# A change to a kernel

A Trainium2 kernel in Tile for eight cores. Each change is traced through the code before it is run; then its result is given, and at the end why.

## The inputs

From the reference program:

~~~python
kernel_name = 'mk_flamingo_gated_d2_seqx_r8_3512eb'
~~~

The reference program's inputs, by name, type and shape, before any split over the cores:

~~~text
x: bfloat16 [16, 128, 128]
ctx_1024: bfloat16 [16, 128, 128]
g_xattn: bfloat16 [2]
g_ffn: bfloat16 [2]
L0_xattn_w_q: bfloat16 [128, 128]
L0_xattn_b_q: bfloat16 [128]
L0_xattn_w_k: bfloat16 [128, 128]
L0_xattn_b_k: bfloat16 [128]
L0_xattn_w_v: bfloat16 [128, 128]
L0_xattn_b_v: bfloat16 [128]
L0_xattn_w_o: bfloat16 [128, 128]
L0_xattn_b_o: bfloat16 [128]
L0_ffn_gate_w: bfloat16 [128, 64]
L0_ffn_shared_gate_w: bfloat16 [128, 1]
L0_ffn_shared_gate_up_w: bfloat16 [128, 512]
L0_ffn_shared_down_w: bfloat16 [256, 128]
L0_ffn_expert_gate_up_w: bfloat16 [64, 128, 128]
L0_ffn_expert_down_w: bfloat16 [64, 64, 128]
L1_xattn_Wq: bfloat16 [128, 128]
L1_xattn_bq: bfloat16 [128]
L1_xattn_Wk: bfloat16 [128, 128]
L1_xattn_bk: bfloat16 [128]
L1_xattn_Wv: bfloat16 [128, 128]
L1_xattn_bv: bfloat16 [128]
L1_xattn_Wo: bfloat16 [128, 128]
L1_xattn_bo: bfloat16 [128]
L1_ffn_W: bfloat16 [128, 128]
L1_ffn_b: bfloat16 [128]
L1_ffn_V_r: bfloat16 [128, 32]
L1_ffn_C: bfloat16 [128, 32]
~~~

## The kernel

This version passes the check below.

~~~python
import numpy as np
import ml_dtypes
import concourse.bass as bass
import concourse.tile as tile
from concourse import mybir
BF = mybir.dt.bfloat16
F32 = mybir.dt.float32
U32 = mybir.dt.uint32
AF = mybir.ActivationFunctionType
ALU = mybir.AluOpType
AX = mybir.AxisListType
EPS = 1e-5
CS = float(1.0 / np.sqrt(8.0))
B3 = ("core_a", "core_b", "hbm")
def input_shard_spec():
    return {"x": (B3, None, None), "ctx_1024": (B3, None, None)}
def _consts():
    ident = np.eye(128, dtype=np.float32)
    upper = np.triu(np.ones((128, 128), np.float32))
    ones = np.ones((128, 128), np.float32)
    head = (np.arange(128)[:, None] // 16 == np.arange(8)[None, :]).astype(np.float32)
    return np.concatenate([ident, upper, ones, head], axis=1)
def kernel(tc, ins, outs):
    nc = tc.nc
    out = outs[0]
    mm = nc.tensor.matmul
    pools = []
    def pool(cm):
        pools.append(cm)
        return cm.__enter__()
    const = pool(tc.sbuf_pool(name="const", bufs=1))
    work = pool(tc.sbuf_pool(name="work", bufs=2))
    psum = pool(tc.psum_pool(name="psum", bufs=2))
    def ps(shape, dt, tag, name):
        return psum.tile(shape, dt, tag=tag, bufs={"s": 2, "t": 2, "m": 4}[tag], name=name)
    cf = _consts()
    consts_d = nc.inline_tensor(cf.astype(ml_dtypes.bfloat16), name="k_consts")
    rank_np = -(np.arange(8)[None, :] < np.arange(8)[:, None]).astype(np.float32)
    rank_d = nc.inline_tensor(rank_np, name="k_rank")
    def load(eng, name, shape, src):
        t = const.tile(shape, BF, name=name)
        eng.dma_start(out=t[:], in_=src)
        return t
    x = load(nc.sync, "x", [128, 2, 128], ins["x"].rearrange("b s d -> s b d"))
    cst = load(nc.scalar, "cst", [128, cf.shape[1]], consts_d[:])
    ctxt = load(nc.sync, "ctxt", [128, 2, 128], ins["ctx_1024"].rearrange("b s d -> s b d"))
    ident = cst[:, 0:128]
    upper_ones = cst[:, 128:384]
    headm = cst[:, 384:392]
    names = [dict(zip("qkvo", ("w_q", "w_k", "w_v", "w_o"))), dict(zip("qkvo", ("Wq", "Wk", "Wv", "Wo")))]
    bnames = [dict(zip("qkvo", ("b_q", "b_k", "b_v", "b_o"))), dict(zip("qkvo", ("bq", "bk", "bv", "bo")))]
    W = {}
    rows = {}
    brow = const.tile([1, 4, 128], BF, name="brow")
    def loadw(eng, n, l):
        W[n, l] = load(eng, f"w{n}{l}", [128, 128], ins[f"L{l}_xattn_{names[l][n]}"][:, :])
    def loadb(eng, n, l):
        src = ins[f"L{l}_xattn_{bnames[l][n]}"][:]
        if n in "qk":
            k = "qk".index(n) + 2 * l
            eng.dma_start(out=brow[:, k, :], in_=src.unsqueeze(0))
            rows[n, l] = brow[:, k, :]
        else:
            rows[n, l] = load(eng, f"b{n}{l}", [128, 128], src.partition_broadcast(128))
    loadw(nc.scalar, "k", 0)
    loadb(nc.sync, "k", 0)
    loadw(nc.sync, "q", 0)
    loadb(nc.sync, "q", 0)
    gt = const.tile([128, 4], BF, name="gt")
    nc.sync.dma_start(out=gt[:, 0:2], in_=ins["g_xattn"][:].partition_broadcast(128))
    loadw(nc.sync, "v", 0)
    loadb(nc.sync, "v", 0)
    nc.sync.dma_start(out=gt[:, 2:4], in_=ins["g_ffn"][:].partition_broadcast(128))
    loadw(nc.sync, "o", 0)
    loadb(nc.sync, "o", 0)
    wg = const.tile([128, 65], BF, name="wg")
    nc.sync.dma_start(out=wg[:, 0:64], in_=ins["L0_ffn_gate_w"][:, :])
    nc.sync.dma_start(out=wg[:, 64:65], in_=ins["L0_ffn_shared_gate_w"][:, :])
    wgu = const.tile([128, 2, 64, 64], BF, name="wgu")
    def load_gu(c):
        for k2 in range(2):
            nc.sync.dma_start(
                out=wgu[:, k2, 16 * c : 16 * c + 16, :],
                in_=ins["L0_ffn_expert_gate_up_w"][16 * c : 16 * c + 16, :, 64 * k2 : 64 * k2 + 64].rearrange(
                    "e h f -> h e f"
                ),
            )
    for n in "kq":
        loadw(nc.sync, n, 1)
        loadb(nc.sync, n, 1)
    wsgu = load(nc.sync, "wsgu", [128, 512], ins["L0_ffn_shared_gate_up_w"][:, :])
    load_gu(0)
    load_gu(1)
    wsd = load(nc.sync, "wsd", [128, 2, 128], ins["L0_ffn_shared_down_w"].rearrange("(c p) h -> p c h", p=128))
    pid = nc.sync.partition_id()
    rmask = const.tile([64, 8], F32, name="rmask")
    nc.sync.dma_start(out=rmask[:], in_=rank_d[bass.ds(pid, 1), :].flatten().partition_broadcast(64))
    load_gu(2)
    for n in "vo":
        loadw(nc.sync, n, 1)
        loadb(nc.sync, n, 1)
    load_gu(3)
    wd = const.tile([128, 16, 2, 128], BF, name="wd")
    wdv = ins["L0_ffn_expert_down_w"].rearrange("(q e) (i r) h -> (e i) q (r h)", e=4, r=2)
    for c in range(2):
        nc.sync.dma_start(
            out=wd[:, 8 * c : 8 * c + 8].rearrange("p q r h -> p q (r h)"), in_=wdv[:, 8 * c : 8 * c + 8, :]
        )
    wf = load(nc.sync, "wf", [128, 128], ins["L1_ffn_W"][:, :])
    vr = load(nc.sync, "vr", [128, 32], ins["L1_ffn_V_r"][:, :])
    cr = load(nc.sync, "cr", [128, 32], ins["L1_ffn_C"][:, :])
    bf = load(nc.sync, "bf", [128, 128], ins["L1_ffn_b"][:].partition_broadcast(128))
    def ct(shape, dt, name):
        return const.tile(shape, dt, name=name)
    mhalf = ct([128, 2], F32, "mhalf")
    wpad = [ct([128, 2, 2, 8, 16], BF, f"wpad{l}") for l in range(2)]
    bpad = [ct([128, 2, 2, 8, 16], BF, f"bpad{l}") for l in range(2)]
    mpad = ct([128, 2, 2, 8, 16], BF, "mpad")
    v1 = [ct([128, 2, 16, 9], BF, f"v1_{l}") for l in range(2)]
    onesb = ct([128, 256], BF, "onesb")
    headm32 = ct([128, 8], F32, "headm32")
    identf = ct([128, 128], F32, "identf")
    wgf = ct([128, 65], F32, "wgf")
    tg = ct([128, 4], F32, "tg")
    tgbo = [ct([128, 128], F32, f"tgbo{l}") for l in range(2)]
    tgbf = ct([128, 128], F32, "tgbf")
    xp = ct([128, 2, 128], F32, "xp")
    x1 = ct([128, 2, 128], F32, "x1")
    x2 = ct([128, 2, 128], F32, "x2")
    x2p = ct([128, 2, 128], F32, "x2p")
    x3 = ct([128, 2, 128], F32, "x3")
    ctxT = ct([128, 256], BF, "ctxT")
    qT = [ct([128, 2, 2, 128], BF, f"qT{l}") for l in range(2)]
    kTm = [ct([128, 8, 2, 256], BF, f"kTm{l}") for l in range(2)]
    kTp = [ct([128, 2, 256], BF, f"kTp{l}") for l in range(2)]
    vec, act, pl_ = nc.vector, nc.scalar, nc.gpsimd
    wz = ct([128, 512], BF, "wz")
    def zero(t):
        vec.memset(t[:].rearrange("p b g i d -> p (b g i d)").bitcast(U32), 0)
    def warm(n):
        for _ in range(n):
            pd = ps([128, 512], F32, "t", "pd")
            mm(pd[:], wz[:, 0:128], wz[:], start=True, stop=True)
    def stats(xt, mv, ve, name):
        st = work.tile([128, 6], F32, tag="st", bufs=4, name=f"st_{name}")
        vec.bn_stats(st[:], xt)
        vec.bn_aggr(mv, st[:])
        if ve is not None:
            vec.tensor_scalar(ve, mv[:, 1:2], EPS, None, ALU.add)
    def stat_tiles(name):
        return ct([128, 2, 2], F32, f"mv_{name}"), ct([128, 2], F32, f"ve_{name}"), ct([128, 2], F32, f"rs_{name}")
    def power(rs, ve, n):
        pl_.tensor_tensor(rs, ve, mhalf[:, 0:n], ALU.pow)
    def normed(xt, mv, rs, dt, name):
        xn = work.tile([128, 128], dt, tag=f"xn{'b' if dt == BF else 'f'}", bufs=4, name=f"xn_{name}")
        vec.tensor_scalar(xn[:], xt, mv[:, 0:1], rs, ALU.subtract, ALU.mult)
        return xn
    def tr(dst, src, tag="m", eng=None):
        pt = ps([src.shape[-1], 128], BF, tag, "pt")
        nc.tensor.transpose(pt[:], src, ident)
        if eng is vec:
            vec.tensor_copy(dst, pt[:])
        else:
            act.copy(dst, pt[:])
    def pad_row(l, n, eng):
        f = eng.copy if eng is act else eng.tensor_copy
        a = "qk".index(n)
        f(bpad[l][0:1, a, :, :, 0:8], rows[n, l].rearrange("p (g i d) -> p g i d", g=2, i=8))
    def pad_w(n):
        vec.tensor_copy(
            wpad[0][:, "qk".index(n), :, :, 0:8], W[n, 0][:].rearrange("p (g i d) -> p g i d", g=2, i=8)
        )
    def k_proj(l, g):
        pk = ps([128, 256], F32, "m", "pk")
        mm(pk[:], wpad[l][:, 1, g].rearrange("p i d -> p (i d)"), ctxT[:], start=True, stop=False)
        mm(pk[:], bpad[l][:, 1, g].rearrange("p i d -> p (i d)"), onesb[:], start=False, stop=True)
        return pk
    def v_proj(l, b):
        pv = ps([128, 16, 8], F32, "m", "pv")
        mm(pv[:], ctxT[:, 128 * b : 128 * b + 128], W["v", l][:], start=True, stop=True)
        vec.tensor_tensor(
            v1[l][:, b, :, 0:8], pv[:], rows["v", l][:].rearrange("p (h d) -> p h d", d=8), ALU.add
        )
    def q_proj(l, b, xn):
        xnT = work.tile([128, 128], BF, tag="xnT", bufs=2, name="xnT")
        tr(xnT[:], xn[:])
        for g in range(2):
            pq = ps([128, 128], F32, "m", "pq")
            mm(pq[:], wpad[l][:, 0, g].rearrange("p i d -> p (i d)"), xnT[:], start=True, stop=False)
            mm(pq[:], bpad[l][:, 0, g].rearrange("p i d -> p (i d)"), onesb[:, 0:128], start=False, stop=True)
            act.mul(qT[l][:, b, g, :], pq[:], CS)
    units = [(0, 0), (0, 1), (1, 0), (1, 1)]
    class Attn:
        def __init__(self, l, xres, xo):
            self.l, self.xres, self.xo = l, xres, xo
            self.po, self.qm, self.pT, self.sm, self.st = {}, {}, {}, {}, {}
        def S(self, k):
            b, g = units[k // 2]
            hh = k % 2
            sm = ps([128, 4, 128], F32, "s", "sm")
            mm(
                sm[:],
                qT[self.l][:, b, g, :],
                kTm[self.l][:, 4 * hh : 4 * hh + 4, g, 128 * b : 128 * b + 128],
                start=True,
                stop=True,
            )
            self.sm[k] = sm
        def X(self, k):
            b, g = units[k // 2]
            hh = k % 2
            vec.tensor_reduce(mpad[:, b, g, 4 * hh : 4 * hh + 4, 8:9], self.sm[k][:], AX.X, ALU.max, negate=True)
        def M(self, u):
            b, g = units[u]
            pq = ps([128, 128], F32, "m", "pqm")
            mm(pq[:], ident, qT[self.l][:, b, g, :], start=True, stop=False)
            mm(pq[:], mpad[:, b, g].rearrange("p i d -> p (i d)"), ident, start=False, stop=True)
            self.pq = pq
        def Q(self, u):
            self.qm[u] = work.tile([128, 128], BF, tag="qm", bufs=3, name="qm")
            act.copy(self.qm[u][:], self.pq[:])
        def T(self, k):
            b, g = units[k // 2]
            st = ps([128, 4, 128], F32, "t", "st")
            for i in range(4):
                mm(
                    st[:, i, :],
                    kTm[self.l][:, 4 * (k % 2) + i, g, 128 * b : 128 * b + 128],
                    self.qm[k // 2][:],
                    start=True,
                    stop=True,
                )
            self.st[k] = st
        def E(self, k):
            self.pT[k] = work.tile([128, 4, 128], BF, tag="pT", bufs=3, name="pT")
            act.activation(self.pT[k][:], self.st[k][:], AF.Exp)
        def A(self, k):
            b, g = units[k // 2]
            if b not in self.po:
                self.po[b] = ps([128, 16, 9], F32, "m", f"po{b}")
            for i in range(4):
                h = 8 * g + 4 * (k % 2) + i
                mm(self.po[b][:, h, :], self.pT[k][:, i, :], v1[self.l][:, b, h, :], start=True, stop=True)
        def F(self, b):
            po = self.po[b]
            rc = work.tile([128, 16, 1], F32, tag="rc", name="rc")
            vec.reciprocal(rc[:], po[:, :, 8:9])
            self.on = work.tile([128, 16, 8], BF, tag="on", name="on")
            vec.tensor_tensor(self.on[:], po[:, :, 0:8], rc[:].to_broadcast([128, 16, 8]), ALU.mult)
        def G(self, b):
            oT = work.tile([128, 128], BF, tag="oT", name="oT")
            tr(oT[:], self.on[:].rearrange("p h d -> p (h d)"))
            self.pw = ps([128, 128], F32, "m", "pw")
            mm(self.pw[:], oT[:], W["o", self.l][:], start=True, stop=True)
        def R(self, b):
            l = self.l
            vec.scalar_tensor_tensor(self.xo[b], self.pw[:], tg[:, l : l + 1], self.xres[b], ALU.mult, ALU.add)
        def run(self, steps, extra=None):
            for step in steps.split():
                if step[0].islower():
                    extra[step]()
                else:
                    getattr(self, step[0])(int(step[1]))
    PIPE = (
        "S2 X2 M0 Q0 S3 X3 S4 X4 T0 E0 T1 M1 Q1 E1 S5 X5 S6 X6 A0 T2 E2 M2 Q2 S7 X7 A1 T3 E3 A2 T4 E4 M3 Q3 A3 F0 "
        "T5 E5 A4 T6 E6 G0 A5 T7 R0 E7"
    )
    E = mybir.EngineType
    order = tc.manual_schedule(engines={E.PE, E.DVE, E.Activation, E.Pool})
    order.__enter__()
    pl_.memset(mhalf[:], -0.5)
    pl_.memset(onesb[:], 1.0)
    pl_.memset(v1[0][:], 1.0)
    vec.memset(wz[:].bitcast(U32), 0)
    zero(wpad[0])
    zero(bpad[0])
    vec.memset(bpad[0][0:1, 1, :, :, 8:9], 1.0)
    zero(mpad)
    vec.tensor_copy(headm32[:], headm)
    warm(6)
    for b in range(2):
        tr(ctxT[:, 128 * b : 128 * b + 128], ctxt[:, b, :])
    mva, vea, rsa = stat_tiles("a0")
    stats(x[:, 0, :], mva[:, 0], None, "a00")
    stats(x[:, 1, :], mva[:, 1], None, "a01")
    vec.tensor_scalar(vea[:], mva[:, :, 1], EPS, None, ALU.add)
    power(rsa[:], vea[:], 2)
    pad_w("k")
    pad_row(0, "k", act)
    warm(1)
    pk = [k_proj(0, g) for g in range(2)]
    pad_row(0, "q", act)
    for g in range(2):
        act.copy(kTp[0][:, g, :], pk[g][:])
    pad_w("q")
    xn = {0: normed(x[:, 0, :], mva[:, 0], rsa[:, 0:1], BF, "a00")}
    warm(2)
    def mask0(i, g, eng=None):
        if eng is act:
            act.mul(kTm[0][:, i, g, :], kTp[0][:, g, :], headm32[:, i : i + 1])
        else:
            vec.tensor_scalar(kTm[0][:, i, g, :], kTp[0][:, g, :], headm32[:, i : i + 1], None, ALU.mult)
    for i in range(4):
        mask0(i, 0)
    q_proj(0, 0, xn[0])
    at0 = Attn(0, [xp[:, b, :] for b in range(2)], [x1[:, b, :] for b in range(2)])
    at0.run("S0")
    for i in range(4, 8):
        mask0(i, 0)
    at0.run("S1 X0")
    xn[1] = normed(x[:, 1, :], mva[:, 1], rsa[:, 1:2], BF, "a01")
    for i in range(4):
        mask0(i, 1, act)
    at0.run("X1")
    warm(1)
    for i in range(4, 8):
        mask0(i, 1)
    at0.run(PIPE.split(" S4")[0])
    q_proj(0, 1, xn[1])
    act.activation(tg[:], gt[:], AF.Tanh)
    for b in range(2):
        v_proj(0, b)
    pl_.tensor_scalar(tgbo[0][:], rows["o", 0][:], tg[:, 0:1], None, ALU.mult)
    pl_.tensor_tensor(xp[:], x[:], tgbo[0][:].unsqueeze(1).to_broadcast([128, 2, 128]), ALU.add)
    pl_.tensor_copy(identf[:], ident)
    pl_.tensor_copy(wgf[:], wg[:])
    pl_.memset(wpad[1][:], 0.0)
    pl_.memset(bpad[1][:], 0.0)
    pl_.memset(bpad[1][0:1, 1, :, :, 8:9], 1.0)
    pl_.memset(v1[1][:], 1.0)
    pl_.memset(kTm[1][:, 0:4], 0.0)
    pl_.memset(kTm[1][:, 4:8], 0.0)
    pad_row(1, "k", pl_)
    pad_row(1, "q", pl_)
    at0.run("S4" + PIPE.split(" S4")[1])
    cnts = ct([64, 8, 1], F32, "cnts")
    of = ct([128, 2, 128], BF, "of")
    every = ct([128, 2, 8, 128], BF, "every")
    hiT = ct([128, 256], BF, "hiT")
    xfT = ct([128, 256], F32, "xfT")
    mask = ct([128, 2, 64], BF, "mask")
    WT = ct([64, 256], BF, "WT")
    t8 = ct([128, 2, 8], F32, "t8")
    nm = ct([128, 2], F32, "nm")
    ex = ct([128, 2, 64], F32, "ex")
    mvf, vef, rsf = stat_tiles("f")
    xf = {}
    pf = {}
    pl = ps([128, 2, 65], F32, "m", "pl")
    def r_stat(b):
        stats(x1[:, b, :], mvf[:, b], vef[:, b : b + 1], f"f{b}")
        power(rsf[:, b : b + 1], vef[:, b : b + 1], 1)
    def r_norm(b):
        xf[b] = normed(x1[:, b, :], mvf[:, b], rsf[:, b : b + 1], F32, f"f{b}")
        pf[b] = ps([128, 128], F32, "s", "pxf")
        nc.tensor.transpose(pf[b][:], xf[b][:], identf[:])
        act.copy(xfT[:, 128 * b : 128 * b + 128], pf[b][:])
    def r_logit(b):
        mm(pl[:, b, :], xfT[:, 128 * b : 128 * b + 128], wgf[:], start=True, stop=True)
    def r_hi(b):
        vec.tensor_copy(hiT[:, 128 * b : 128 * b + 128], xfT[:, 128 * b : 128 * b + 128])
    def r_top(b):
        vec.max(t8[:, b, :], pl[:, b, 0:64])
        rep = work.tile([128, 64], F32, tag="rep", name="rep")
        vec.match_replace(rep[:], t8[:, b, :], pl[:, b, 0:64], -3.0e38)
        vec.tensor_tensor(mask[:, b, :], rep[:], pl[:, b, 0:64], ALU.not_equal)
        vec.tensor_scalar(nm[:, b : b + 1], t8[:, b, 0:1], -1.0, None, ALU.mult)
        act.activation(ex[:, b, :], pl[:, b, 0:64], AF.Exp, bias=nm[:, b : b + 1])
    def w1T(n):
        pt = ps([128, 128], BF, "t", "ptw")
        nc.tensor.transpose(pt[:], W[n, 1][:], ident)
        if n in "kq":
            act.copy(wpad[1][:, "qk".index(n), :, :, 0:8], pt[:].rearrange("p (g i d) -> p g i d", g=2, i=8))
        else:
            t = ct([128, 128], BF, f"wT{n}")
            act.copy(t[:], pt[:])
            W[n, 1] = t
    def mask1(i):
        nc.sync.dma_start(out=kTm[1][16 * i : 16 * i + 16, i], in_=kTp[1][16 * i : 16 * i + 16])
    w1T("k")
    w1T("q")
    r_stat(0)
    at0.run("A6 A7 F1")
    r_norm(0)
    at0.G(1)
    r_logit(0)
    at0.R(1)
    r_stat(1)
    for g in range(2):
        pk = k_proj(1, g)
        act.copy(kTp[1][:, g, :], pk[:])
    for i in range(8):
        mask1(i)
    r_hi(0)
    r_top(0)
    warm(3)
    r_norm(1)
    r_logit(1)
    r_hi(1)
    r_top(1)
    thz = ct([128, 2, 1], F32, "thz")
    act.activation(thz[:], pl[:, :, 64:65], AF.Tanh, scale=0.5)
    dumm = ct([128, 2], F32, "dumm")
    act.activation(dumm[:, 0:1], thz[:, 0, :], AF.Silu)
    pl_.tensor_scalar(tgbo[1][:], rows["o", 1][:], tg[:, 1:2], None, ALU.mult)
    pp = ps([64, 256], F32, "m", "pp")
    mm(pp[:], mask[:, 0, :], upper_ones, start=True, stop=False)
    mm(pp[:, 128:256], mask[:, 1, :], upper_ones[:, 0:128], start=False, stop=True)
    mycnt = ct([64, 1], F32, "mycnt")
    posT = ct([64, 256], F32, "posT")
    em = ct([128, 2, 64], F32, "em")
    sm8 = ct([128, 2], F32, "sm8")
    rc8 = ct([128, 2], F32, "rc8")
    sg0 = ct([128, 2], F32, "sg0")
    sg = ct([128, 2], F32, "sg")
    pre = ct([64, 8], F32, "pre")
    thr0 = ct([64, 1], F32, "thr0")
    thr = ct([64, 1], F32, "thr")
    WL = ct([64, 256], BF, "WL")
    wbc = ct([128, 16, 256], BF, "wbc")
    wl_d = nc.dram_tensor("wl_scratch", [64, 256], BF)
    vec.tensor_copy(mycnt[:], pp[:, 255:256])
    with tc.collective(replica_groups=[list(range(8))], shared_outs=[cnts[:]], sems=1) as cc:
        (recv,) = cc.sems
        n = cc.remote_dma_broadcast_einops(cnts[:], mycnt[:], remote_sem=recv, repeat="R p f -> S p R f")
        cc.wait_inc(recv, n, acquire=[cnts[:]])
    hb = ct([128, 16, 2, 256], BF, "hb")
    hw = ct([128, 16, 2, 256], BF, "hw")
    gv = wgu[:].rearrange("p a (q e) (f r) -> p a q r (e f)", e=4, r=2)
    py = [ps([128, 128], F32, "m", f"py{b}") for b in range(2)]
    ash = ct([128, 2, 256], BF, "ash")
    xsh = ct([128, 2, 128], F32, "xsh")
    gu = {}
    def mm_gate(q):
        pg = ps([128, 2, 256], F32, "s", "pg")
        pu = ps([128, 2, 256], F32, "t", "pu")
        for r in range(2):
            w = wsgu[:, 128 * r : 128 * r + 128] if q < 0 else gv[:, 0, q, r]
            mm(pg[:, r, :], w, hiT[:], start=True, stop=True)
        for r in range(2):
            w = wsgu[:, 256 + 128 * r : 384 + 128 * r] if q < 0 else gv[:, 1, q, r]
            mm(pu[:, r, :], w, hiT[:], start=True, stop=True)
        gu[q] = [pg, pu]
    def silu(q):
        sl_ = work.tile([128, 2, 256], BF, tag="sil", bufs=3, name="sil")
        act.activation(sl_[:], gu[q][0][:], AF.Silu)
        if q % 2 == 1 and 0 < q < 14:
            us = work.tile([128, 2, 256], BF, tag="us", bufs=3, name="us")
            act.copy(us[:], gu[q][1][:])
            gu[q][1] = us
        gu[q][0] = sl_
    def prod(q):
        vec.tensor_tensor(ash[:] if q < 0 else hb[:, q], gu[q][0][:], gu[q][1][:], ALU.mult)
    def scale(q):
        e = pl_ if q % 3 == 1 else vec
        e.tensor_tensor(hw[:, q], hb[:, q], wbc[:, q, :].unsqueeze(1).to_broadcast([128, 2, 256]), ALU.mult)
    def down(q):
        for r in range(2):
            for b in range(2):
                mm(
                    py[b][:],
                    hw[:, q, r, 128 * b : 128 * b + 128],
                    wd[:, q, r, :],
                    start=(q == 0 and r == 0),
                    stop=(q == 10 and r == 1),
                )
    for b in range(2):
        vec.scalar_tensor_tensor(
            em[:, b], ex[:, b], 1.0, mask[:, b, :], ALU.mult, ALU.mult, accum_out=sm8[:, b : b + 1]
        )
    vec.reciprocal(rc8[:], sm8[:])
    for b in range(2):
        wtok = work.tile([128, 64], BF, tag="wtok", name="wtok")
        vec.tensor_scalar(wtok[:], em[:, b], rc8[:, b : b + 1], None, ALU.mult)
        tr(WT[:, 128 * b : 128 * b + 128], wtok[:], "m", vec)
    mm_gate(-1)
    mm_gate(0)
    silu(-1)
    silu(0)
    mm_gate(1)
    vec.tensor_copy(posT[:], pp[:])
    vec.tensor_scalar(sg0[:], thz[:, :, 0], 0.5, 0.5, ALU.mult, ALU.add)
    vec.tensor_scalar(sg[:], sg0[:], tg[:, 2:3], None, ALU.mult)
    prod(-1)
    vec.scalar_tensor_tensor(
        pre[:], cnts[:].rearrange("p r f -> p (r f)"), 1.0, rmask[:], ALU.mult, ALU.mult, accum_out=thr0[:]
    )
    vec.tensor_scalar(thr[:], thr0[:], 64.0, None, ALU.add)
    vec.scalar_tensor_tensor(WL[:], posT[:], thr[:, 0:1], WT[:], ALU.is_le, ALU.mult)
    nc.sync.dma_start(out=wl_d[:, :], in_=WL[:])
    for c in range(2):
        for e4 in range(4):
            src = wl_d[:, :].rearrange("(q e) t -> e q t", e=4)[e4][8 * c : 8 * c + 8]
            (nc.sync if e4 % 2 == 0 else nc.gpsimd).dma_start(
                out=wbc[32 * e4 : 32 * e4 + 32, 8 * c : 8 * c + 8, :], in_=src.partition_broadcast(32)
            )
    prod(0)
    psh = []
    def shared_down(b):
        psh.append(ps([128, 128], F32, "m", "psh"))
        for c in range(2):
            mm(psh[b][:], ash[:, c, 128 * b : 128 * b + 128], wsd[:, c, :], start=(c == 0), stop=(c == 1))
        vec.scalar_tensor_tensor(xsh[:, b, :], psh[b][:], sg[:, b : b + 1], x1[:, b, :], ALU.mult, ALU.add)
    vrT = ct([32, 128], BF, "vrT")
    crT = ct([32, 128], BF, "crT")
    weff = ct([128, 128], BF, "weff")
    def ffn_w():
        tr(vrT[:], vr[:])
        tr(crT[:], cr[:])
        pwf = ps([128, 128], F32, "m", "pwf")
        mm(pwf[:], wf[:], ident, start=True, stop=False)
        mm(pwf[:], vrT[:], crT[:], start=False, stop=True)
        act.copy(weff[:], pwf[:])
        pl_.tensor_scalar(tgbf[:], bf[:], tg[:, 3:4], None, ALU.mult)
    late = {10: [0], 11: [2, 1], 12: [3], 13: [4, 5], 14: [6], 15: [7, 8]}
    for q in range(1, 16):
        silu(q)
        if q < 15:
            mm_gate(q + 1)
        prod(q)
        if q == 1:
            shared_down(0)
            shared_down(1)
        if q == 4:
            w1T("v")
            w1T("o")
        if q in (5, 6):
            v_proj(1, q - 5)
        if q == 12:
            ffn_w()
        if q in late:
            for d in late[q]:
                scale(d)
            for d in late[q]:
                if d % 3 != 1:
                    down(d)
            if q in (12, 14):
                down({12: 1, 14: 4}[q])
    act.activation(dumm[:, 1:2], gu[15][0][:, 0, 0:1], AF.Exp)
    for q in (13, 9, 11, 12, 14, 15, 10):
        scale(q)
        if q % 3 != 1:
            down(q)
        if q == 11:
            down(7)
    down(13)
    down(10)
    for b in range(2):
        vec.scalar_tensor_tensor(x2[:, b, :], py[b][:], tg[:, 2:3], xsh[:, b, :], ALU.mult, ALU.add)
    mvb, veb, rsb = stat_tiles("a1")
    for b in range(2):
        stats(x2[:, b, :], mvb[:, b], None, f"a1{b}")
    vec.tensor_scalar(veb[:], mvb[:, :, 1], EPS, None, ALU.add)
    power(rsb[:], veb[:], 2)
    pl_.tensor_tensor(x2p[:], x2[:], tgbo[1][:].unsqueeze(1).to_broadcast([128, 2, 128]), ALU.add)
    xn = [normed(x2[:, b, :], mvb[:, b], rsb[:, b : b + 1], BF, f"a1{b}") for b in range(2)]
    q_proj(1, 0, xn[0])
    at1 = Attn(1, [x2p[:, b, :] for b in range(2)], [x3[:, b, :] for b in range(2)])
    at1.run("S0 S1 X0 X1")
    at1.run(PIPE.split(" M0")[0])
    q_proj(1, 1, xn[1])
    at1.run("M0" + PIPE.split(" M0")[1])
    mvg, veg, rsg = stat_tiles("g")
    x3p = {}
    with tc.collective(replica_groups=[list(range(8))], shared_outs=[every[:]], sems=2) as cc:
        def f_stat(b):
            stats(x3[:, b, :], mvg[:, b], veg[:, b : b + 1], f"g{b}")
            power(rsg[:, b : b + 1], veg[:, b : b + 1], 1)
            x3p[b] = work.tile([128, 128], F32, tag="x3p", name="x3p")
            pl_.tensor_tensor(x3p[b][:], x3[:, b, :], tgbf[:], ALU.add)
        def f_out(b):
            xn = normed(x3[:, b, :], mvg[:, b], rsg[:, b : b + 1], BF, f"g{b}")
            xnT = work.tile([128, 128], BF, tag="xnT", bufs=2, name="xnT")
            tr(xnT[:], xn[:])
            pf_ = ps([128, 128], F32, "m", "pf")
            mm(pf_[:], xnT[:], weff[:], start=True, stop=True)
            return pf_
        def f_send(b, pf_):
            vec.scalar_tensor_tensor(of[:, b, :], pf_[:], tg[:, 3:4], x3p[b][:], ALU.mult, ALU.add)
            n = cc.remote_dma_broadcast_einops(
                every[:, b], of[:, b, :], remote_sem=cc.sems[b], repeat="R p f -> S p R f"
            )
            cc.wait_inc(cc.sems[b], n, acquire=[every[:, b]])
            nc.sync.dma_start(out=out.rearrange("(r b) s d -> b s r d", r=8)[b], in_=every[:, b])
        f_stat(0)
        at1.run("A6 A7 F1")
        p0 = f_out(0)
        at1.run("G1")
        f_send(0, p0)
        at1.run("R1")
        f_stat(1)
        p1 = f_out(1)
        f_send(1, p1)
    order.__exit__(None, None, None)
    for cm in reversed(pools):
        cm.__exit__(None, None, None)
~~~

## The check

Each version is built for the chip and then run in the instruction-level simulator with its race detector on. The run must end, and the outputs must be finite and agree with the reference within bounds. A version can fail by a data race, a semaphore race, a deadlock, NaN or inf, wrong values, a read of memory that it has not written, or a refusal by the build. The simulator fills memory that was never written with NaN and refuses most reads of bytes that still belong to an earlier tile. Tile gives a tile its slot at its first write; tiles of one tag take their slots in the order in which the code first writes them, while other ready work may be reordered; a deadlock over slots is found when the kernel is built.

## Change 1, to the kernel above

~~~diff
--- before.py
+++ after.py
@@ -32,7 +32,7 @@
     work = pool(tc.sbuf_pool(name="work", bufs=2))
     psum = pool(tc.psum_pool(name="psum", bufs=2))
     def ps(shape, dt, tag, name):
-        return psum.tile(shape, dt, tag=tag, bufs={"s": 2, "t": 2, "m": 4}[tag], name=name)
+        return psum.tile(shape, dt, tag=tag, bufs={"s": 2, "t": 3, "m": 3}[tag], name=name)
     cf = _consts()
     consts_d = nc.inline_tensor(cf.astype(ml_dtypes.bfloat16), name="k_consts")
     rank_np = -(np.arange(8)[None, :] < np.arange(8)[:, None]).astype(np.float32)
@@ -193,7 +193,7 @@
     class Attn:
         def __init__(self, l, xres, xo):
             self.l, self.xres, self.xo = l, xres, xo
-            self.po, self.qm, self.pT, self.sm, self.st = {}, {}, {}, {}, {}
+            self.qm, self.pT, self.sm, self.st, self.oT, self.on = {}, {}, {}, {}, {}, {}
         def S(self, k):
             b, g = units[k // 2]
             hh = k % 2
@@ -236,22 +236,24 @@
             act.activation(self.pT[k][:], self.st[k][:], AF.Exp)
         def A(self, k):
             b, g = units[k // 2]
-            if b not in self.po:
-                self.po[b] = ps([128, 16, 9], F32, "m", f"po{b}")
+            if k == 0:
+                self.po = ps([128, 2, 16, 9], F32, "m", "po")
             for i in range(4):
                 h = 8 * g + 4 * (k % 2) + i
-                mm(self.po[b][:, h, :], self.pT[k][:, i, :], v1[self.l][:, b, h, :], start=True, stop=True)
+                mm(self.po[:, b, h, :], self.pT[k][:, i, :], v1[self.l][:, b, h, :], start=True, stop=True)
         def F(self, b):
-            po = self.po[b]
             rc = work.tile([128, 16, 1], F32, tag="rc", name="rc")
-            vec.reciprocal(rc[:], po[:, :, 8:9])
-            self.on = work.tile([128, 16, 8], BF, tag="on", name="on")
-            vec.tensor_tensor(self.on[:], po[:, :, 0:8], rc[:].to_broadcast([128, 16, 8]), ALU.mult)
+            vec.reciprocal(rc[:], self.po[:, b, :, 8:9])
+            self.on[b] = work.tile([128, 16, 8], BF, tag="on", name="on")
+            vec.tensor_tensor(
+                self.on[b][:], self.po[:, b, :, 0:8], rc[:].to_broadcast([128, 16, 8]), ALU.mult
+            )
         def G(self, b):
-            oT = work.tile([128, 128], BF, tag="oT", name="oT")
-            tr(oT[:], self.on[:].rearrange("p h d -> p (h d)"))
+            self.oT[b] = work.tile([128, 128], BF, tag="oT", name="oT")
+            tr(self.oT[b][:], self.on[b][:].rearrange("p h d -> p (h d)"))
+        def P(self, b):
             self.pw = ps([128, 128], F32, "m", "pw")
-            mm(self.pw[:], oT[:], W["o", self.l][:], start=True, stop=True)
+            mm(self.pw[:], self.oT[b][:], W["o", self.l][:], start=True, stop=True)
         def R(self, b):
             l = self.l
             vec.scalar_tensor_tensor(self.xo[b], self.pw[:], tg[:, l : l + 1], self.xres[b], ALU.mult, ALU.add)
@@ -263,7 +265,7 @@
                     getattr(self, step[0])(int(step[1]))
     PIPE = (
         "S2 X2 M0 Q0 S3 X3 S4 X4 T0 E0 T1 M1 Q1 E1 S5 X5 S6 X6 A0 T2 E2 M2 Q2 S7 X7 A1 T3 E3 A2 T4 E4 M3 Q3 A3 F0 "
-        "T5 E5 A4 T6 E6 G0 A5 T7 R0 E7"
+        "T5 E5 A4 T6 E6 A5 T7 E7 G0 A6 A7 P0 F1"
     )
     E = mybir.EngineType
     order = tc.manual_schedule(engines={E.PE, E.DVE, E.Activation, E.Pool})
@@ -293,8 +295,7 @@
     for g in range(2):
         act.copy(kTp[0][:, g, :], pk[g][:])
     pad_w("q")
-    xn = {0: normed(x[:, 0, :], mva[:, 0], rsa[:, 0:1], BF, "a00")}
-    warm(2)
+    xn = [normed(x[:, b, :], mva[:, b], rsa[:, b : b + 1], BF, f"a0{b}") for b in range(2)]
     def mask0(i, g, eng=None):
         if eng is act:
             act.mul(kTm[0][:, i, g, :], kTp[0][:, g, :], headm32[:, i : i + 1])
@@ -303,20 +304,22 @@
     for i in range(4):
         mask0(i, 0)
     q_proj(0, 0, xn[0])
+    q_proj(0, 1, xn[1])
     at0 = Attn(0, [xp[:, b, :] for b in range(2)], [x1[:, b, :] for b in range(2)])
     at0.run("S0")
     for i in range(4, 8):
         mask0(i, 0)
     at0.run("S1 X0")
-    xn[1] = normed(x[:, 1, :], mva[:, 1], rsa[:, 1:2], BF, "a01")
-    for i in range(4):
-        mask0(i, 1, act)
+    warm(2)
+    mask0(0, 1, act)
+    mask0(1, 1, act)
+    mask0(2, 1)
+    mask0(3, 1)
     at0.run("X1")
     warm(1)
     for i in range(4, 8):
         mask0(i, 1)
     at0.run(PIPE.split(" S4")[0])
-    q_proj(0, 1, xn[1])
     act.activation(tg[:], gt[:], AF.Tanh)
     for b in range(2):
         v_proj(0, b)
@@ -366,8 +369,55 @@
         vec.tensor_tensor(mask[:, b, :], rep[:], pl[:, b, 0:64], ALU.not_equal)
         vec.tensor_scalar(nm[:, b : b + 1], t8[:, b, 0:1], -1.0, None, ALU.mult)
         act.activation(ex[:, b, :], pl[:, b, 0:64], AF.Exp, bias=nm[:, b : b + 1])
+    hb = ct([128, 16, 2, 256], BF, "hb")
+    hw = ct([128, 16, 2, 256], BF, "hw")
+    gv = wgu[:].rearrange("p a (q e) (f r) -> p a q r (e f)", e=4, r=2)
+    ash = ct([128, 2, 256], BF, "ash")
+    xsh = ct([128, 2, 128], F32, "xsh")
+    gu = {}
+    EVAC = (1, 3, 5, 7, 9, 11, 13)
+    POOL_PROD = (1, 3, 5, 7)
+    POOL_SCALE = (0, 2, 4, 6, 8)
+    DVE_AT = {8: [1], 9: [3], 10: [5], 11: [7], 12: [9], 13: [10], 14: [11, 12], 15: [13, 14, 15]}
+    POOL_AT = {8: [0], 9: [2], 10: [4], 11: [6], 12: [8]}
+    DOWN_AT = {9: [1], 10: [3, 0], 11: [5], 12: [7, 2], 13: [9], 14: [10, 4], 15: [11, 12], 16: [6, 13, 14, 8, 15]}
+    DOWN = [d for q in sorted(DOWN_AT) for d in DOWN_AT[q]]
+    def mm_gate(q):
+        pg = ps([128, 2, 256], F32, "s", "pg")
+        pu = ps([128, 2, 256], F32, "t", "pu")
+        for r in range(2):
+            w = wsgu[:, 128 * r : 128 * r + 128] if q < 0 else gv[:, 0, q, r]
+            mm(pg[:, r, :], w, hiT[:], start=True, stop=True)
+        for r in range(2):
+            w = wsgu[:, 256 + 128 * r : 384 + 128 * r] if q < 0 else gv[:, 1, q, r]
+            mm(pu[:, r, :], w, hiT[:], start=True, stop=True)
+        gu[q] = [pg, pu]
+    def silu(q):
+        sl_ = work.tile([128, 2, 256], BF, tag="sil", bufs=5, name="sil")
+        act.activation(sl_[:], gu[q][0][:], AF.Silu)
+        if q in EVAC:
+            us = work.tile([128, 2, 256], BF, tag="us", bufs=4, name="us")
+            act.copy(us[:], gu[q][1][:])
+            gu[q][1] = us
+        gu[q][0] = sl_
+    def prod(q):
+        e = pl_ if q in POOL_PROD else vec
+        e.tensor_tensor(ash[:] if q < 0 else hb[:, q], gu[q][0][:], gu[q][1][:], ALU.mult)
+    def scale(q):
+        e = pl_ if q in POOL_SCALE else vec
+        e.tensor_tensor(hw[:, q], hb[:, q], wbc[:, q, :].unsqueeze(1).to_broadcast([128, 2, 256]), ALU.mult)
+    def down(q):
+        for r in range(2):
+            for b in range(2):
+                mm(
+                    py[:, b, :],
+                    hw[:, q, r, 128 * b : 128 * b + 128],
+                    wd[:, q, r, :],
+                    start=(q == DOWN[0] and r == 0 and b == 0),
+                    stop=(q == DOWN[-1] and r == 1 and b == 1),
+                )
     def w1T(n):
-        pt = ps([128, 128], BF, "t", "ptw")
+        pt = ps([128, 128], BF, "m", "ptw")
         nc.tensor.transpose(pt[:], W[n, 1][:], ident)
         if n in "kq":
             act.copy(wpad[1][:, "qk".index(n), :, :, 0:8], pt[:].rearrange("p (g i d) -> p g i d", g=2, i=8))
@@ -377,26 +427,32 @@
             W[n, 1] = t
     def mask1(i):
         nc.sync.dma_start(out=kTm[1][16 * i : 16 * i + 16, i], in_=kTp[1][16 * i : 16 * i + 16])
+    at0.run("R0")
+    r_stat(0)
+    at0.G(1)
     w1T("k")
     w1T("q")
-    r_stat(0)
-    at0.run("A6 A7 F1")
-    r_norm(0)
-    at0.G(1)
-    r_logit(0)
+    warm(1)
+    at0.P(1)
     at0.R(1)
     r_stat(1)
+    r_norm(0)
     for g in range(2):
         pk = k_proj(1, g)
         act.copy(kTp[1][:, g, :], pk[:])
     for i in range(8):
         mask1(i)
+    r_logit(0)
+    warm(3)
     r_hi(0)
+    r_norm(1)
+    w1T("v")
+    w1T("o")
     r_top(0)
-    warm(3)
-    r_norm(1)
+    warm(1)
     r_logit(1)
     r_hi(1)
+    mm_gate(-1)
     r_top(1)
     thz = ct([128, 2, 1], F32, "thz")
     act.activation(thz[:], pl[:, :, 64:65], AF.Tanh, scale=0.5)
@@ -424,46 +480,8 @@
         (recv,) = cc.sems
         n = cc.remote_dma_broadcast_einops(cnts[:], mycnt[:], remote_sem=recv, repeat="R p f -> S p R f")
         cc.wait_inc(recv, n, acquire=[cnts[:]])
-    hb = ct([128, 16, 2, 256], BF, "hb")
-    hw = ct([128, 16, 2, 256], BF, "hw")
-    gv = wgu[:].rearrange("p a (q e) (f r) -> p a q r (e f)", e=4, r=2)
-    py = [ps([128, 128], F32, "m", f"py{b}") for b in range(2)]
-    ash = ct([128, 2, 256], BF, "ash")
-    xsh = ct([128, 2, 128], F32, "xsh")
-    gu = {}
-    def mm_gate(q):
-        pg = ps([128, 2, 256], F32, "s", "pg")
-        pu = ps([128, 2, 256], F32, "t", "pu")
-        for r in range(2):
-            w = wsgu[:, 128 * r : 128 * r + 128] if q < 0 else gv[:, 0, q, r]
-            mm(pg[:, r, :], w, hiT[:], start=True, stop=True)
-        for r in range(2):
-            w = wsgu[:, 256 + 128 * r : 384 + 128 * r] if q < 0 else gv[:, 1, q, r]
-            mm(pu[:, r, :], w, hiT[:], start=True, stop=True)
-        gu[q] = [pg, pu]
-    def silu(q):
-        sl_ = work.tile([128, 2, 256], BF, tag="sil", bufs=3, name="sil")
-        act.activation(sl_[:], gu[q][0][:], AF.Silu)
-        if q % 2 == 1 and 0 < q < 14:
-            us = work.tile([128, 2, 256], BF, tag="us", bufs=3, name="us")
-            act.copy(us[:], gu[q][1][:])
-            gu[q][1] = us
-        gu[q][0] = sl_
-    def prod(q):
-        vec.tensor_tensor(ash[:] if q < 0 else hb[:, q], gu[q][0][:], gu[q][1][:], ALU.mult)
-    def scale(q):
-        e = pl_ if q % 3 == 1 else vec
-        e.tensor_tensor(hw[:, q], hb[:, q], wbc[:, q, :].unsqueeze(1).to_broadcast([128, 2, 256]), ALU.mult)
-    def down(q):
-        for r in range(2):
-            for b in range(2):
-                mm(
-                    py[b][:],
-                    hw[:, q, r, 128 * b : 128 * b + 128],
-                    wd[:, q, r, :],
-                    start=(q == 0 and r == 0),
-                    stop=(q == 10 and r == 1),
-                )
+    mm_gate(0)
+    vec.tensor_copy(posT[:], pp[:])
     for b in range(2):
         vec.scalar_tensor_tensor(
             em[:, b], ex[:, b], 1.0, mask[:, b, :], ALU.mult, ALU.mult, accum_out=sm8[:, b : b + 1]
@@ -472,16 +490,9 @@
     for b in range(2):
         wtok = work.tile([128, 64], BF, tag="wtok", name="wtok")
         vec.tensor_scalar(wtok[:], em[:, b], rc8[:, b : b + 1], None, ALU.mult)
-        tr(WT[:, 128 * b : 128 * b + 128], wtok[:], "m", vec)
-    mm_gate(-1)
-    mm_gate(0)
-    silu(-1)
-    silu(0)
-    mm_gate(1)
-    vec.tensor_copy(posT[:], pp[:])
+        tr(WT[:, 128 * b : 128 * b + 128], wtok[:])
     vec.tensor_scalar(sg0[:], thz[:, :, 0], 0.5, 0.5, ALU.mult, ALU.add)
     vec.tensor_scalar(sg[:], sg0[:], tg[:, 2:3], None, ALU.mult)
-    prod(-1)
     vec.scalar_tensor_tensor(
         pre[:], cnts[:].rearrange("p r f -> p (r f)"), 1.0, rmask[:], ALU.mult, ALU.mult, accum_out=thr0[:]
     )
@@ -491,9 +502,13 @@
     for c in range(2):
         for e4 in range(4):
             src = wl_d[:, :].rearrange("(q e) t -> e q t", e=4)[e4][8 * c : 8 * c + 8]
-            (nc.sync if e4 % 2 == 0 else nc.gpsimd).dma_start(
+            nc.sync.dma_start(
                 out=wbc[32 * e4 : 32 * e4 + 32, 8 * c : 8 * c + 8, :], in_=src.partition_broadcast(32)
             )
+    silu(-1)
+    silu(0)
+    mm_gate(1)
+    prod(-1)
     prod(0)
     psh = []
     def shared_down(b):
@@ -511,42 +526,30 @@
         mm(pwf[:], wf[:], ident, start=True, stop=False)
         mm(pwf[:], vrT[:], crT[:], start=False, stop=True)
         act.copy(weff[:], pwf[:])
-        pl_.tensor_scalar(tgbf[:], bf[:], tg[:, 3:4], None, ALU.mult)
-    late = {10: [0], 11: [2, 1], 12: [3], 13: [4, 5], 14: [6], 15: [7, 8]}
+    py = None
+    pl_.tensor_scalar(tgbf[:], bf[:], tg[:, 3:4], None, ALU.mult)
     for q in range(1, 16):
         silu(q)
         if q < 15:
             mm_gate(q + 1)
         prod(q)
-        if q == 1:
-            shared_down(0)
-            shared_down(1)
-        if q == 4:
-            w1T("v")
-            w1T("o")
+        for d in DVE_AT.get(q, ()):
+            scale(d)
+        for d in POOL_AT.get(q, ()):
+            scale(d)
+        if q in (3, 4):
+            shared_down(q - 3)
         if q in (5, 6):
             v_proj(1, q - 5)
-        if q == 12:
-            ffn_w()
-        if q in late:
-            for d in late[q]:
-                scale(d)
-            for d in late[q]:
-                if d % 3 != 1:
-                    down(d)
-            if q in (12, 14):
-                down({12: 1, 14: 4}[q])
+        if q == 9:
+            py = ps([128, 2, 128], F32, "m", "py")
+        for d in DOWN_AT.get(q, ()):
+            down(d)
     act.activation(dumm[:, 1:2], gu[15][0][:, 0, 0:1], AF.Exp)
-    for q in (13, 9, 11, 12, 14, 15, 10):
-        scale(q)
-        if q % 3 != 1:
-            down(q)
-        if q == 11:
-            down(7)
-    down(13)
-    down(10)
+    for d in DOWN_AT[16]:
+        down(d)
     for b in range(2):
-        vec.scalar_tensor_tensor(x2[:, b, :], py[b][:], tg[:, 2:3], xsh[:, b, :], ALU.mult, ALU.add)
+        vec.scalar_tensor_tensor(x2[:, b, :], py[:, b, :], tg[:, 2:3], xsh[:, b, :], ALU.mult, ALU.add)
     mvb, veb, rsb = stat_tiles("a1")
     for b in range(2):
         stats(x2[:, b, :], mvb[:, b], None, f"a1{b}")
@@ -554,12 +557,13 @@
     power(rsb[:], veb[:], 2)
     pl_.tensor_tensor(x2p[:], x2[:], tgbo[1][:].unsqueeze(1).to_broadcast([128, 2, 128]), ALU.add)
     xn = [normed(x2[:, b, :], mvb[:, b], rsb[:, b : b + 1], BF, f"a1{b}") for b in range(2)]
+    warm(4)
     q_proj(1, 0, xn[0])
+    q_proj(1, 1, xn[1])
     at1 = Attn(1, [x2p[:, b, :] for b in range(2)], [x3[:, b, :] for b in range(2)])
     at1.run("S0 S1 X0 X1")
-    at1.run(PIPE.split(" M0")[0])
-    q_proj(1, 1, xn[1])
-    at1.run("M0" + PIPE.split(" M0")[1])
+    at1.run(PIPE.split(" T0")[0])
+    at1.run("T0" + PIPE.split(" T0")[1])
     mvg, veg, rsg = stat_tiles("g")
     x3p = {}
     with tc.collective(replica_groups=[list(range(8))], shared_outs=[every[:]], sems=2) as cc:
@@ -582,14 +586,15 @@
             )
             cc.wait_inc(cc.sems[b], n, acquire=[every[:, b]])
             nc.sync.dma_start(out=out.rearrange("(r b) s d -> b s r d", r=8)[b], in_=every[:, b])
+        at1.run("R0")
         f_stat(0)
-        at1.run("A6 A7 F1")
+        at1.G(1)
+        ffn_w()
+        at1.run("P1 R1")
+        f_stat(1)
         p0 = f_out(0)
-        at1.run("G1")
+        p1 = f_out(1)
         f_send(0, p0)
-        at1.run("R1")
-        f_stat(1)
-        p1 = f_out(1)
         f_send(1, p1)
     order.__exit__(None, None, None)
     for cm in reversed(pools):
~~~

### Trace

1. Hunks in order.
 - `ps`: tag `t` goes from 2 to 3 bufs, `m` from 4 to 3.
 - `Attn`: one `po` tile `[128, 2, 16, 9]` replaces two; `on` and `oT` become dicts; `G` is split into `G` and `P`.
 - `PIPE`: new tail `A5 T7 E7 G0 A6 A7 P0 F1`, without `R0`.
 - Layer 0 start: both `normed` and both `q_proj` come early; masks are redistributed; warms move.
 - Router: the gate/silu/prod/scale/down helpers move up, with new tables; `py` is one tile; `ptw` moves to tag `m`; `w1T("v")`, `w1T("o")` and `mm_gate(-1)` come earlier.
 - After the counts: `mm_gate(0)` and `posT` come earlier; WT is evacuated on ScalarE; all `wbc` loads go on sync.
 - Expert loop and tail: new order; `ffn_w` goes into the last collective block; both `f_out` precede both `f_send`.

2. PSUM space. 2 + 3 + 3 = 8 tiles. The largest is `[128, 2, 256]` F32 = 2048 bytes, one bank; `po` is 2·16·9·4 = 1152 bytes and `py` 1024. Eight banks exist, so it fits. SBUF grows by two `sil` and one `us` buffer, 3 KiB per partition. The large tiles (`wgu` 16 KiB, `hb` 16, `hw` 16, `kTm` 2×8, `wd` 8, `wbc` 8) leave the total far below the limit.

3. Does `po` in one bank lose data? Each `mm(self.po[:, b, h, :], ..., start=True, stop=True)` is a complete group. The Trainium skill (PSUM) says the first-matmul flag clears bits over the bank and not data, so earlier columns keep their values, and nothing is accumulated afterwards. `F(0)` reads `po[:, 0]` on VectorE and `A4` then writes `po[:, 1]` in the same bank. Tile serializes two engines on one bank within a tensor, so A4 waits for F0. F0 needs only A0–A3, which precede it. No collision and no cycle.

4. `m` slots in layer 0, PE in program order. `q_proj` uses `pt`, `pq`, `pq`, each emptied by ScalarE before any later dependency. `M0` is released by `Q0`, each `pv` by VectorE. `po` starts at A0 and lives to F1. M2 and M3 add one each, released by Q2 and Q3. At the tail, G0's `pt` and then P0's `pw` join `po`: two live at a time, three slots. F1 waits on A7 only. `R0` then frees `pw`. Then G1's `pt`, two `ptw`, P1's `pw`, and two `pk` each have a reader that waits on nothing later on PE. Closed.

5. `t`, `s`, `qm` and `pT` in the new PIPE. S2 needs X0, issued already; S4 needs X2. T3 reuses the bank of T0 after E0. `E3` reuses `pT[0]` after A0; A0 precedes T2 on PE. `E7` reuses `pT[4]` after A4, which precedes T6. Q3 reuses `qm[0]`, last read by T1. S4 needs `qT[..., 1]`: `q_proj(0, 1, xn[1])` now comes before S0. S2 and S3 need the group-1 masks: 0 and 1 on ScalarE, 2 to 7 on VectorE, all issued before `PIPE.split(" S4")[0]`. `M3` needs X6 and X7, both earlier.

6. `G`/`P`/`R` names. `self.on[0]` is written in F0 and read in G0; `self.oT[0]` in G0 and read in P0; `on` and `oT` have two buffers. `self.pw` is overwritten by P1 only after `R0` has been issued, in both layers. Does layer 0 compute x1[0] before `r_stat(0)`? `at0.run("R0")` stands immediately before it. Closed.

7. Router section. `pl` gets its slot at `r_logit(0)`; the `ptw` tiles of v and o make three live. `W["v", 1]` and `W["o", 1]` come from DMAs that wait on no compute, so PE and ScalarE only stall for them; `W` is rebound before `v_proj(1, ...)`. `r_logit(1)` shares `pl`'s bank with the readers of `r_top(0)`: VectorE and ScalarE reads are earlier in program, so PE waits for them, and they depend on `r_logit(0)` only. `mm_gate(-1)` takes an `s` slot after the copy of `pxf` 0 and reads `hiT` after both `r_hi` calls. `pp` joins `pl` at most; `thz` ends `pl`, `posT` ends `pp`. WT's `pt` fits.

8. Could ScalarE wait in a circle through WT? Its order is ex0, ex1, thz, dumm, WT copies, silu(-1), silu(0). WT needs `wtok` on VectorE, which needs em and `rc8`, from `ex` and `mask`. VectorE reaches those before `pre`, which waits for the counts broadcast; the send needs `mycnt`, written earlier. `WL` then needs WT and posT, both issued. No circle.

9. `wbc` now uses only sync. Every source is `wl_d`, written on sync from `WL`. The Trainium skill (DMA) warns that one queue does not order a read after a write; the order is Tile's dependency on the `wl_d` bytes, with its completion semaphore. The eight destinations cover 4 partition groups × 2 halves, the whole of `wbc`.

10. Expert loop slots. `s`: -1, 0, then `mm_gate(1)` waits silu(-1), issued before it. `t`: -1, 0, 1; `mm_gate(2)` waits prod(-1), issued before the loop. Middle trip q = 7: silu(7), then `us`, `mm_gate(8)`, Pool prod(7). `t` tiles of 1..13 odd end at the ScalarE copy, the others at VectorE. `sil` with five buffers: silu(4) waits prod(-1), silu(6) waits prod(1). `us` with four: q = 9 waits prod(1). Last q = 15: no further gate; prod(15) reads `pu` on VectorE.

11. Pool operands. `POOL_PROD` = 1, 3, 5, 7 is inside `EVAC`, so `gu[q][1]` is the SBUF `us` tile and `gu[q][0]` the SBUF `sil`; Pool touches no PSUM. Pool scales read `hb` and `wbc`, SBUF.

12. Completeness of the tables. VectorE scales 1, 3, 5, 7, 9–15; Pool scales 0, 2, 4, 6, 8: sixteen. Downs: 1, 3, 0, 5, 7, 2, 9, 10, 4, 11, 12, 6, 13, 14, 8, 15: sixteen, each once. Each scale precedes its down: 1 at 8/9, 0 at 8/10, 4 at 10/14, 6 at 11 and 8 at 12 against 16, 13–15 at 15 against 16. Every `hb[:, q]` is produced before its scale. Key 16 is issued after the loop.

13. Does `py` with two halves accumulate correctly? `start` is true only for d = 1, r = 0, b = 0. That clears the bank's bits on all four quadrants. The first b = 1 matmul has start False and meets clear bits on columns 128–255, so it overwrites; later ones add. No other tile shares the bank, and no second start occurs. `stop` falls on d = 15, r = 1, b = 1, the last matmul issued, and `py` is read after it. `down` finds `py` through the enclosing scope, assigned at q = 9 before the first down. Alone in `m` then, it blocks nobody.

14. Tail. `q_proj(1, 1)` precedes S4. `tgbf` is now written before the loop, before `f_stat`. `weff` is written in `ffn_w`, before `f_out(0)`; the `pt` tiles of `vrT` and `crT`, and `pwf`, are freed by ScalarE. Both `f_out`: pt, pf0, pt, pf1, at most three live, and the second `pt` is emptied independently of `f_send`. `x3p` and `xnT` hold two each, as needed. The sends keep one semaphore per b, with distinct `every[:, b]` regions.

15. Forecast: no fault found. The riskiest new access is the unstarted first write of `py[:, 1, :]`, closed by `start=(q == DOWN[0] and r == 0 and b == 0)` in a bank of its own; next is the `m` pool at three, closed by the count at G0/P0. A pass is expected.

Verdict before the run: it passes the check (chance of passing: 85 in 100).

### Result

The version passed the check.

## Why change 1 passed

A near version read memory that it had not written, or went out of bounds:

~~~text
concourse.bass_interp.WorkerFailure: Worker process crashed during simulation: 1 (exit code 1), 2 (exit code 1), 3 (exit code 1), 4 (exit code 1), 5 (exit code 1), 6 (exit code 1), 7 (exit code 1), 8 (exit code 1)
Worker 1 raised RuntimeError: Attempt to read data for sbuf tensor tgbf_187 (id: 48) accessed memory that's uninitialized
(The other workers' errors are in this exception's `raised`, and on stderr.)
~~~

From that version to this one:

~~~diff
--- before.py
+++ after.py
@@ -527,6 +527,6 @@
         mm(pwf[:], vrT[:], crT[:], start=False, stop=True)
         act.copy(weff[:], pwf[:])
-        pl_.tensor_scalar(tgbf[:], bf[:], tg[:, 3:4], None, ALU.mult)
     py = None
+    pl_.tensor_scalar(tgbf[:], bf[:], tg[:, 3:4], None, ALU.mult)
     for q in range(1, 16):
         silu(q)
~~~

The change moves `ffn_w()` from `if q == 12:` in the expert loop into the last collective block, where it runs after `f_stat(0)` and `at1.G(1)`. `f_stat(0)` issues `pl_.tensor_tensor(x3p[b][:], x3[:, b, :], tgbf[:], ALU.add)`, so `tgbf` must be written earlier.

In the near version its only writer stood inside `ffn_w`. In program order the read came first, and a write that stands later in the code supplies nothing to an earlier read. The message names exactly that: the run stopped on a read of `tgbf_187` as "uninitialized". The diff to the passing version moves one line.

Here `pl_.tensor_scalar(tgbf[:], bf[:], tg[:, 3:4], None, ALU.mult)` stands before `for q in range(1, 16):`, after `tg` is formed. In the kernel before the change, the call at q = 12 also preceded `f_stat(0)`. `weff`, the result left in `ffn_w`, is first read in `f_out(0)`, after the call.

The rule that a tile must be written before it is read comes from the check's description and the message.

On a chip. No chip run of this version is shown, and a pass in the simulator leaves that open.

The trace in hindsight. Step 14 decided the point that the near run shows: "`tgbf` is now written before the loop, before `f_stat`". Step 15 ranks `py` and the `m` pool as riskier; the pass settles both for the simulator. One start clears the `py` bank and the b = 1 half then overwrites. Three `m` slots suffice: `po` with G0's `pt` and then with P0's `pw` at the tail, and `pl` with two `ptw` in the router. No step rested on left-out lines.

To carry over. When a helper call is moved later in a kernel, list every tile the helper writes and find each one's first reader; a side result such as `tgbf` can be read before the helper's main result, `weff`.
